# A change to a kernel

A Trainium2 kernel in raw Bass. Each change is traced through the code before it is run; then its result is given, and at the end why.

## The inputs

The reference program's inputs, by name, type and shape:

~~~text
x: float32 [16, 128, 128]
ctx_1024: float32 [16, 128, 128]
L0_xattn_Wq: float32 [128, 128]
L0_xattn_bq: float32 [128]
L0_xattn_Wk: float32 [128, 128]
L0_xattn_bk: float32 [128]
L0_xattn_Wv: float32 [128, 128]
L0_xattn_bv: float32 [128]
L0_xattn_Wo: float32 [128, 128]
L0_xattn_bo: float32 [128]
L0_ffn_router_w: float32 [128, 8]
L0_ffn_router_b: float32 [8]
L0_ffn_w1: float32 [8, 128, 1024]
L0_ffn_b1: float32 [8, 1024]
L0_ffn_w2: float32 [8, 512, 128]
L0_ffn_b2: float32 [8, 128]
~~~

## The kernel

This version passes the check below.

~~~python
import concourse.bass as bass
from concourse import mybir
from contextlib import ExitStack
B = 16
S = 128
D = 128
HEADS = 16
HD = D // HEADS
E = 8
F = 512
PAIRS = B // 2
TOKENS = B * S
TILES = TOKENS // S + E - 1
TOKEN_COL, EXPERT_COL = 2 * D, 2 * D + 1
WIDTH = 2 * D + 2
NO_TOKEN = 2 * TOKENS
FIRST = 4
PARTS = 3
SLOTS = 6
ROWS = SLOTS * HD
DEPTH = 64
HALF = HEADS // 2
EPS = 1e-5
def xattn_ffn(nc, x, ctx_in, columns, row_vectors, w1, b1, w2, b2, out):
    f32, bf16, f16 = mybir.dt.float32, mybir.dt.bfloat16, mybir.dt.float16
    i32, u32 = mybir.dt.int32, mybir.dt.uint32
    ALU = mybir.AluOpType
    ACT = mybir.ActivationFunctionType
    X = mybir.AxisListType.X
    qk_dram = nc.dram_tensor("qk_stacked", (PAIRS, 2, ROWS, 2, HALF, 2 * S), bf16).ap()
    tiles_dram = nc.dram_tensor("tile_rows", (TILES * S, WIDTH), f32).ap()
    with ExitStack() as stack:
        def sb(name, shape, dt=f32):
            return stack.enter_context(nc.sbuf_tensor(name, shape, dt))
        def sem(name):
            return stack.enter_context(nc.semaphore(name))
        ident = sb("ident", [128, 128])
        ident_bf = sb("ident_bf", [128, 128], bf16)
        below = sb("below", [128, 128], bf16)
        ones_bf = sb("ones_bf", [128, 128], bf16)
        ones = sb("ones", [128, 128])
        pick = sb("pick", [128, HEADS], bf16)
        number = sb("number", [128, E])
        token_no = sb("token_no", [128, 2], i32)
        empty = sb("empty", [128, WIDTH])
        eps = sb("eps", [128, 1])
        power = sb("power", [128, B])
        columns_sb = sb("columns_sb", [128, 4 * D + E + 3])
        wq_sb, wk_sb, wv_sb, wo_sb = (columns_sb[:, k * D:(k + 1) * D] for k in range(4))
        rw_sb = columns_sb[:, 4 * D:4 * D + E]
        bq_sb, bk_sb, bv_sb = (columns_sb[:, 4 * D + E + k:4 * D + E + k + 1] for k in range(3))
        row_vectors_sb = sb("row_vectors_sb", [128, D + E])
        bo_sb, rb_sb = row_vectors_sb[:, 0:D], row_vectors_sb[:, D:D + E]
        w1_sb = sb("w1_sb", [128, E * 2 * F])
        b1_sb = sb("b1_sb", [128, E * 2 * F])
        w2_sb = sb("w2_sb", [128, E * F])
        b2_sb = sb("b2_sb", [128, E * D])
        x_all = sb("x_all", [128, B, D])
        ctx_all = sb("ctx_all", [128, B, D])
        v_all = sb("v_all", [128, B, D])
        xb_all = x_all
        bv_cols = sb("bv_cols", [128, 128])
        obias = sb("obias", [128, D])
        stats1 = sb("stats1", [128, B, 6])
        mv1 = sb("mv1", [128, B, 2])
        var1 = sb("var1", [128, B])
        rstd1 = sb("rstd1", [128, B])
        staged = [sb(f"staged{u}", [128, 4, D]) for u in range(2)]
        stagedT = [sb(f"stagedT{u}", [128, 4 * S]) for u in range(2)]
        qkf = [sb(f"qkf{u}", [128, 2, 2 * S]) for u in range(2)]
        resid = [sb(f"resid{u}", [128, 2, 2 * S]) for u in range(2)]
        high = [sb(f"high{u}", [128, 2, 2 * S], bf16) for u in range(2)]
        parts = [sb(f"parts{u}", [128, 2 * SLOTS, 2 * S], bf16) for u in range(2)]
        qk = [sb(f"qk{c}", [128, 2, HALF, 2 * S], bf16) for c in range(2)]
        rowmax = [sb(f"rowmax{u}", [128, HEADS]) for u in range(2)]
        maxres = [sb(f"maxres{u}", [128, HEADS]) for u in range(2)]
        maxparts = [sb(f"maxparts{u}", [128, 2, 8, HALF], bf16) for u in range(2)]
        maxT = [sb(f"maxT{u}", [128, S], bf16) for u in range(2)]
        probsT = [sb(f"probsT{f}", [128, 4 * S]) for f in range(4)]
        vpad = [sb(f"vpad{u}", [128, HEADS, 32]) for u in range(2)]
        oT = sb("oT", [128, 4 * S])
        rsum = sb("rsum", [128, HEADS])
        att = sb("att", [128, HEADS, HD])
        attT = sb("attT", [128, S])
        rows = sb("rows", [128, 4, WIDTH])
        x2 = [sb(f"x2_{u}", [128, D]) for u in range(2)]
        stats2 = sb("stats2", [128, 6])
        mv2 = [sb(f"mv2{u}", [128, 2]) for u in range(2)]
        var2 = [sb(f"var2{u}", [128, 1]) for u in range(2)]
        rstd2 = [sb(f"rstd2{u}", [128, 1]) for u in range(2)]
        x2T = sb("x2T", [128, S])
        logits = sb("logits", [128, 2, E])
        top = sb("top", [128, 2, 8])
        topi = sb("topi", [128, 2, 8], u32)
        onehot = sb("onehot", [128, 2, E], bf16)
        seen = sb("seen", [128, E], bf16)
        filled = sb("filled", [128, E])
        current = sb("current", [128, E])
        another = sb("another", [128, E])
        origin = sb("origin", [128, E])
        handed_out = sb("handed_out", [128, 1])
        counts = sb("counts", [128, 3 * E])
        short = sb("short", [128, E])
        one_more = sb("one_more", [128, E])
        jump = sb("jump", [128, E])
        added = [sb(f"added{k}", [128, 4 + E]) for k in range(4)]
        grown = sb("grown", [128, E])
        in_new = sb("in_new", [128, 2, E])
        place = sb("place", [128, 2, E])
        zero = sb("zero", [128, 2], u32)
        place_at = sb("place_at", [128, 2], u32)
        numbers = [sb(f"numbers{q}", [128, 1], u32) for q in range(4)]
        expert = [sb(f"expert{q}", [1, 1], u32) for q in range(4)]
        got = [sb(f"got{q}", [128, WIDTH]) for q in range(4)]
        gotT = [sb(f"gotT{u}", [128, S]) for u in range(2)]
        up = [sb(f"up{u}", [128, F]) for u in range(2)]
        gate = [sb(f"gate{u}", [128, F]) for u in range(2)]
        sig = [sb(f"sig{u}", [128, F]) for u in range(2)]
        hid, hidT = ([ctx_all[:, k + 4 * u:k + 4 * u + 4, :].rearrange("t b d -> t (b d)") for u in range(2)]
                     for k in (0, 8))
        base = [sb(f"base{q}", [128, D]) for q in range(4)]
        final = [sb(f"final{q}", [128, D]) for q in range(4)]
        bank = [stack.enter_context(nc.psum_tensor(f"bank{n}", [128, 512], f32)) for n in range(8)]
        in_x_first, in_x_rest, in_ctx, in_w, in_ffn = sem("in_x_first"), sem("in_x_rest"), sem("in_ctx"), sem("in_w"), sem("in_ffn")
        consts = sem("consts")
        x_var, x_rstd = sem("x_var"), sem("x_rstd")
        obias_mm, bv_ready, obias_ready, xb_ready = sem("obias_mm"), sem("bv_ready"), sem("obias_ready"), sem("xb_ready")
        staged_ok, T_mm, T_ok = sem("staged_ok"), sem("T_mm"), sem("T_ok")
        P_mm, V_mm = sem("P_mm"), sem("V_mm")
        qkf_ok, high_ok, v_ok = sem("qkf_ok"), sem("high_ok"), sem("v_ok")
        resid_ok, parts_ok = sem("resid_ok"), sem("parts_ok")
        qk_out = [sem("qk_out0"), sem("qk_out1")]
        qk_in = sem("qk_in")
        a_mm, max_ok, maxparts_ok, maxT_mm, maxT_ok = (
            sem(n) for n in ("a_mm", "max_ok", "maxparts_ok", "maxT_mm", "maxT_ok"))
        b_mm, probs_ok, vpad_ok, pv_mm, oT_ok, o_mm, att_ok, attT_mm, attT_ok, wo_mm = (
            sem(n) for n in ("b_mm", "probs_ok", "vpad_ok", "pv_mm", "oT_ok", "o_mm", "att_ok",
                             "attT_mm", "attT_ok", "wo_mm"))
        x2_var, x2_rstd, x2n_ok, x2T_mm, x2T_ok, lg_mm, lg_read = (
            sem(n) for n in ("x2_var", "x2_rstd", "x2n_ok", "x2T_mm", "x2T_ok", "lg_mm", "lg_read"))
        onehot_ok, rank_mm, rank_read, meta_ok, wo_read, row_ok, onehot_read, eps_added = (
            sem(n) for n in ("onehot_ok", "rank_mm", "rank_read", "meta_ok", "wo_read", "row_ok", "onehot_read", "eps_added"))
        tiles_empty = sem("tiles_empty")
        placed = [sem("placed0"), sem("placed1")]
        loaded = [sem(f"loaded{q}") for q in range(4)]
        scattered = [sem(f"scattered{q}") for q in range(4)]
        gotT_mm, gotT_ok, h_mm, gate_ok, up_ok, sig_ok, hid_ok, hidT_mm, hidT_ok, y_mm, base_ok, final_ok = (
            sem(n) for n in ("gotT_mm", "gotT_ok", "h_mm", "gate_ok", "up_ok", "sig_ok", "hid_ok",
                             "hidT_mm", "hidT_ok", "y_mm", "base_ok", "final_ok"))
        expert_ok = sem("expert_ok")
        N_IN_FFN = 3 * E + 1
        def wait(eng, s, value):
            if isinstance(value, int) and value <= 0:
                return
            eng.wait_ge(s, value)
        def before(b, n):
            return not isinstance(b, int) or b >= n
        def run_front(eng, ahead, step, depth=1, before_last=lambda: None):
            for k in range(depth):
                ahead(k, k % 2)
            for k in range(2):
                ahead(k + depth, (k + depth) % 2)
                step(k, k % 2, 0)
            steady = (PAIRS - depth) // 2
            with eng.Fori(1, steady) as i:
                for u in range(2):
                    ahead(2 * i + u + depth, (u + depth) % 2)
                    step(2 * i + u, u, i)
            for k in range(2 * steady, PAIRS):
                if k + depth < PAIRS:
                    ahead(k + depth, (k + depth) % 2)
                if k == PAIRS - 1:
                    before_last()
                step(k, k % 2, k // 2)
        def slot(slot_fn, b):
            slot_fn(b, b // 2, b % 2, b // 2 % 2, 0 <= b < B, b + 1 < B, 1 <= b <= B, 2 <= b <= B + 1,
                    b % 2 == 0 and b >= 4)
        def run_slots(eng, slot_fn):
            for b in range(6):
                slot(slot_fn, b)
            with eng.Fori(0, (B - 8) // 4) as i:
                for k in range(6, 10):
                    slot_fn(4 * i + k, 2 * i + k // 2, k % 2, k // 2 % 2, True, True, True, True, k % 2 == 0)
            for b in range(B - 2, B + 3):
                slot(slot_fn, b)
        def run_tiles(eng, step_fn):
            def peeled(j):
                step_fn(j, j // 4, j % 4, lambda k: 0 <= j + k < TILES)
            for j in range(4):
                peeled(j)
            with eng.Fori(1, (TILES - 3) // 4) as i:
                for q in range(4):
                    step_fn(4 * i + q, i, q, lambda k: True)
            for j in range(4 * ((TILES - 3) // 4), TILES + 2):
                peeled(j)
        block = stack.enter_context(nc.Block())
        @block.sync
        def _(sp):
            sp.dma_start(x_all[:, 0:FIRST, :], x[0:FIRST, :, :].rearrange("b t d -> t b d")).then_inc(in_x_first, 16)
            sp.dma_start(x_all[:, FIRST:B, :], x[FIRST:B, :, :].rearrange("b t d -> t b d")).then_inc(in_x_rest, 16)
            def write_parts(pair, u):
                sp.wait_ge(parts_ok, 2 * pair + 2)
                dst = qk_dram[bass.ds(pair, 1), :, :, :, :, :].rearrange(
                    "o q (r d) p i t -> (d p i) (o q r) t", r=SLOTS)
                sp.dma_start(dst, parts[u][:, :, :]).then_inc(qk_out[u], 16)
            def load_qk(pair, c):
                for h in range(2):
                    src = qk_dram[bass.ds(pair, 1), :, :, h, :, :].rearrange("o q k i t -> k (o q) (i t)")
                    dst = qk[c][64 * h:64 * h + ROWS, :, :, :].rearrange("k q i t -> k q (i t)")
                    sp.dma_start(dst, src).then_inc(qk_in, 16)
            def load_expert(e):
                sp.dma_start(w1_sb[:, bass.ds(e * (2 * F), 2 * F)],
                             w1[bass.ds(e, 1), :, :].rearrange("o p f -> (o p) f")).then_inc(in_ffn, 16)
                sp.dma_start(w2_sb[:, bass.ds(e * F, F)].rearrange("p (c d) -> p c d", d=D),
                             w2[bass.ds(e, 1), :, :].rearrange("o (c p) d -> p (o c) d", p=128)
                             ).then_inc(in_ffn, 16)
                sp.dma_start(b1_sb[:, bass.ds(e * (2 * F), 2 * F)],
                             b1[bass.ds(e, 1), :].rearrange("o f -> (o f)").partition_broadcast(128)
                             ).then_inc(in_ffn, 16)
            sp.wait_ge(consts, 1)
            sp.dma_start(tiles_dram.rearrange("(j s) w -> s j w", s=S),
                         empty[:, :].unsqueeze(1).to_broadcast([S, TILES, WIDTH])).then_inc(tiles_empty, 16)
            for pair in range(4):
                write_parts(pair, pair % 2)
            load_qk(0, 0)
            with sp.Fori(2, PAIRS // 2) as i:
                for u in range(2):
                    write_parts(2 * i + u, u)
            sp.wait_ge(qk_in, 32)
            load_qk(1, 1)
            for u in range(2):
                sp.wait_ge(qk_out[u], 16 * (PAIRS // 2))
            def slot_fn(b, p, u, c, now, nxt, prev, prev2, route):
                if now and u == 0 and not (isinstance(p, int) and p in (0, PAIRS - 1)):
                    sp.wait_ge(qk_in, 32 * (p + 1))
                    wait(sp, b_mm, 4 * b)
                    load_qk(p + 1, 1 - c)
                if now and u == 1:
                    load_expert(p)
                if isinstance(b, int) and b == B - 1:
                    sp.dma_start(b2_sb[:, :], b2.partition_broadcast(128)).then_inc(in_ffn, 16)
            run_slots(sp, slot_fn)
            def load_tile(j, q):
                sp.dma_start(got[q][:, :], tiles_dram[bass.ds(j * S, S), :]).then_inc(loaded[q], 16)
            for k in range(2):
                sp.wait_ge(placed[k], 16 * PAIRS)
            for q in range(3):
                load_tile(q, q)
            def step_fn(j, i, q, has):
                if has(3):
                    wait(sp, gotT_mm, j)
                    wait(sp, base_ok, j)
                    load_tile(j + 3, (q + 3) % 4)
            run_tiles(sp, step_fn)
        @block.gpsimd
        def _(pool):
            g = nc.gpsimd
            g.memset(ident[:, :], 0.0)
            g.memset(power[:, :], -0.5)
            g.memset(empty[:, :], 0.0)
            pool.drain()
            g.affine_select(out=ident[:, :], in_=ident[:, :], compare_op=ALU.not_equal, fill=1.0,
                            base=0, pattern=[[-1, 128]], channel_multiplier=1)
            g.memset(ones[:, :], 1.0)
            pool.drain()
            g.memset(empty[:, TOKEN_COL:TOKEN_COL + 1].bitcast(u32), NO_TOKEN).then_inc(consts, 1)
            def rstd_of_x(k, lo, hi):
                pool.wait_ge(x_var, k + 1)
                g.tensor_scalar(var1[:, lo:hi], mv1[:, lo:hi, 1], EPS, None, ALU.add)
                pool.drain()
                g.tensor_tensor(rstd1[:, lo:hi], var1[:, lo:hi], power[:, lo:hi], ALU.pow).then_inc(x_rstd, 1)
            rstd_of_x(0, 0, FIRST)
            g.memset(ones_bf[:, :], 1.0)
            g.memset(pick[:, :], 0.0)
            g.memset(eps[:, :], EPS)
            g.memset(seen[:, :], 0.0)
            for t in (filled, current, handed_out, *added):
                g.memset(t[:, :], 0.0)
            g.memset(zero[:, :], 0)
            for u in range(2):
                g.memset(maxparts[u][:, :, :, :], 0.0)
                g.memset(vpad[u][:, :, :], 0.0)
            pool.drain()
            g.affine_select(out=below[:, :], in_=ones_bf[:, :], compare_op=ALU.is_gt, fill=0.0,
                            base=0, pattern=[[1, 128]], channel_multiplier=-1)
            g.iota(number[:, :], pattern=[[1, E]], base=0, channel_multiplier=0,
                   allow_small_or_imprecise_dtypes=True)
            g.iota(token_no[:, :], pattern=[[S, 2]], base=0, channel_multiplier=1)
            for u in range(2):
                g.memset(vpad[u][:, :, HD:HD + 1], 1.0)
            rstd_of_x(1, FIRST, B)
            for h in range(2):
                for a in range(PARTS):
                    half = pick[:, HALF * h:HALF * (h + 1)]
                    g.affine_select(out=half, in_=half, compare_op=ALU.not_equal,
                                    fill=-1.0, base=-(64 * h + HALF * a),
                                    pattern=[[-1, HALF]], channel_multiplier=1)
                    pool.drain()
            g.tensor_copy(ident_bf[:, :], ident[:, :]).then_inc(consts, 1)
            with pool.Fori(0, PAIRS // 2) as i:
                for u in range(2):
                    pair = 2 * i + u
                    pool.wait_ge(high_ok, pair + 1)
                    g.tensor_tensor(resid[u][:, :, :], qkf[u][:, :, :], high[u][:, :, :],
                                    ALU.subtract).then_inc(resid_ok, 1)
            pool.wait_ge(obias_ready, 1)
            pool.wait_ge(v_ok, PAIRS)
            def hand_out(p):
                ranks = counts[:, 0:2 * E].rearrange("t (k e) -> t k e", k=2)
                over_pair = lambda a: a[:, :].unsqueeze(1).to_broadcast([128, 2, E])
                pool.wait_ge(rank_read, p - 1)
                g.tensor_tensor(short[:, :], counts[:, 2 * E:3 * E], filled[:, :], ALU.subtract)
                g.tensor_tensor(in_new[:, :, :], ranks, over_pair(filled), ALU.subtract)
                g.tensor_tensor(place[:, :, :], ranks, over_pair(current), ALU.add)
                pool.drain()
                g.tensor_scalar(one_more[:, :], short[:, :], 0.0, float(S), ALU.is_gt, ALU.mult)
                g.tensor_scalar(another[:, :], short[:, :], float(S), float(S), ALU.is_gt, ALU.mult)
                pool.drain()
                g.tensor_scalar(in_new[:, :, :], in_new[:, :, :], 0.0, None, ALU.is_ge)
                g.tensor_tensor(added[0][:, 4:], one_more[:, :], another[:, :], ALU.add)
                g.tensor_scalar(grown[:, :], short[:, :], 0.0, None, ALU.is_gt)
                pool.drain()
                g.tensor_tensor(added[1][:, 4:], added[0][:, 4:], added[0][:, 3:3 + E], ALU.add)
                g.tensor_tensor(filled[:, :], filled[:, :], added[0][:, 4:], ALU.add)
                pool.drain()
                g.tensor_tensor(added[2][:, 4:], added[1][:, 4:], added[1][:, 2:2 + E], ALU.add)
                g.tensor_tensor(origin[:, :], filled[:, :], current[:, :], ALU.add)
                pool.drain()
                g.tensor_tensor(added[3][:, 4:], added[2][:, 4:], added[2][:, 0:E], ALU.add)
                g.tensor_scalar(origin[:, :], origin[:, :], handed_out[:, 0:1], None, ALU.subtract)
                pool.drain()
                g.tensor_tensor(jump[:, :], added[3][:, 4:], origin[:, :], ALU.subtract)
                g.tensor_tensor(handed_out[:, :], handed_out[:, :], added[3][:, 3 + E:4 + E], ALU.add)
                pool.drain()
            def find_places(p):
                over_pair = lambda a: a[:, :].unsqueeze(1).to_broadcast([128, 2, E])
                g.tensor_tensor(in_new[:, :, :], in_new[:, :, :], over_pair(jump), ALU.mult)
                g.tensor_tensor(grown[:, :], grown[:, :], jump[:, :], ALU.mult)
                pool.drain()
                g.tensor_tensor(place[:, :, :], place[:, :, :], in_new[:, :, :], ALU.add)
                g.tensor_tensor(current[:, :], current[:, :], grown[:, :], ALU.add)
                pool.drain()
                g.tensor_tensor(place[:, :, :], place[:, :, :], onehot[:, :, :], ALU.mult).then_inc(onehot_read, 1)
                for n in (4, 2, 1):
                    pool.drain()
                    if n == 1:
                        pool.wait_ge(meta_ok, p - 1)
                        pool.wait_ge(row_ok, 2 * (p - 1))
                    g.tensor_tensor(place[:, :, 0:n], place[:, :, 0:n], place[:, :, n:2 * n], ALU.add)
            def scatter_rows(q, c):
                pool.drain()
                g.tensor_copy(place_at[:, :].unsqueeze(2), place[:, :, 0:1])
                pool.drain()
                for k in range(2):
                    g.indirect_dma_start(tiles_dram[:, :], bass.IndirectOffsetOnAxis(place_at[:, k:k + 1], 0),
                                         rows[:, 2 * c + k, :], None).then_inc(placed[k], 16)
            def slot_fn(b, p, u, c, now, nxt, prev, prev2, route):
                if nxt:
                    wait(pool, pv_mm, 4 * b)
                    g.tensor_copy(vpad[1 - u][:, :, 0:HD],
                                  v_all[:, bass.ds(b + 1, 1), :].rearrange("k o (h c) -> k (o h) c", h=HEADS)
                                  ).then_inc(vpad_ok, 1)
                if now:
                    xb = xb_all[:, bass.ds(b, 1), :].rearrange("t o d -> t (o d)")
                    g.tensor_tensor(xb, xb, obias[:, :], ALU.add).then_inc(xb_ready, 1)
                if route:
                    hand_out(p)
                if prev:
                    w = 1 - u
                    pool.wait_ge(x2_var, b)
                    g.tensor_tensor(var2[w][:, :], mv2[w][:, 1:2], eps[:, :], ALU.add).then_inc(eps_added, 1)
                    pool.wait_ge(eps_added, b)
                    g.tensor_tensor(rstd2[w][:, :], var2[w][:, :], power[:, 0:1], ALU.pow).then_inc(x2_rstd, 1)
                if route:
                    find_places(p)
                    scatter_rows(p - 2, c)
            slot(slot_fn, -1)
            pool.wait_ge(tiles_empty, 16)
            run_slots(pool, slot_fn)
            pool.wait_ge(in_ffn, 16 * N_IN_FFN)
            def note_expert(j, i, q, used):
                pool.wait_ge(loaded[q], 16 * (i + 1))
                wait(pool, y_mm, used)
                g.tensor_tensor(expert[q][:, :], got[q][0:1, EXPERT_COL:WIDTH].bitcast(u32), zero[0:1, 0:1],
                                ALU.add).then_inc(expert_ok, 1)
            note_expert(0, 0, 0, 0)
            def step_fn(j, i, q, has):
                if has(1):
                    note_expert(j + 1, i + (q + 1) // 4, (q + 1) % 4, j - 2)
                if has(0):
                    wait(pool, scattered[q], 16 * i)
                    pool.wait_ge(expert_ok, j + 1)
                    g.tensor_tensor(numbers[q][:, :], got[q][:, TOKEN_COL:EXPERT_COL].bitcast(u32), zero[:, 0:1],
                                    ALU.add)
                    e = pool.value_load(got[q][0:1, EXPERT_COL:WIDTH].bitcast(i32), min_val=0, max_val=E - 1)
                    wait(pool, base_ok, j - 1)
                    wait(pool, final_ok, j - 1)
                    g.tensor_tensor(base[q][:, :], got[q][:, 0:D], b2_sb[:, bass.ds(e * D, D)],
                                    ALU.add).then_inc(base_ok, 1)
                elif has(-2):
                    pool.wait_ge(final_ok, j - 1)
                if has(-2):
                    k = (q - 2) % 4
                    g.indirect_dma_start(out, bass.IndirectOffsetOnAxis(numbers[k][:, :], 0),
                                         final[k][:, :], None, bounds_check=TOKENS - 1,
                                         oob_is_err=False).then_inc(scattered[k], 16)
            run_tiles(pool, step_fn)
            for q in range(4):
                pool.wait_ge(scattered[q], 16 * ((TILES - q + 3) // 4))
        @block.scalar
        def _(act):
            a = nc.scalar
            act.dma_start(columns_sb[:, :], columns).then_inc(in_w, 16)
            act.dma_start(row_vectors_sb[:, :], row_vectors.partition_broadcast(128)).then_inc(in_w, 16)
            act.dma_start(ctx_all[:, :, :], ctx_in.rearrange("b t d -> t b d")).then_inc(in_ctx, 16)
            act.wait_ge(in_x_first, 16)
            a.copy(var2[0][:, :], x_all[:, 0, 0:1])
            act.wait_ge(in_w, 32)
            def evac_T(pair, u):
                act.wait_ge(T_mm, pair + 1)
                wait(act, V_mm, pair - 1)
                a.copy(stagedT[u][:, :], bank[u][:, :]).then_inc(T_ok, 1)
            def evac_P(pair, u, half):
                act.wait_ge(P_mm, pair + 1)
                wait(act, resid_ok, pair - 1)
                a.activation(qkf[u][:, 0, :], bank[2 + u][:, 0:2 * S], ACT.Identity, bias=bq_sb[:, 0:1])
                a.activation(qkf[u][:, 1, :], bank[2 + u][:, 2 * S:4 * S], ACT.Identity,
                             bias=bk_sb[:, 0:1]).then_inc(qkf_ok, 1)
                act.wait_ge(qkf_ok, pair + 1)
                wait(act, parts_ok, 2 * pair - 2)
                a.copy(high[u][:, :, :], qkf[u][:, :, :]).then_inc(high_ok, 1)
                act.wait_ge(V_mm, pair + 1)
                a.copy(v_all[:, bass.ds(2 * pair, 2), :].rearrange("k b d -> k (b d)"),
                       bank[4 + u][:, 0:2 * D]).then_inc(v_ok, 1)
            def slot_fn(b, p, u, c, now, nxt, prev, prev2, route):
                def exps(f):
                    act.wait_ge(b_mm, 4 * b + f + 1)
                    wait(act, pv_mm, 4 * b + f - 3)
                    a.activation(probsT[f][:, :], bank[2 + f % 2][:, :], ACT.Exp,
                                 scale=float(HD) ** -0.5).then_inc(probs_ok, 1)
                if now:
                    for f in range(4):
                        exps(f)
                if prev2:
                    act.wait_ge(wo_read, b - 1)
                    if before(b, 6):
                        act.wait_ge(placed[u], 16 * (p - 2))
                    a.copy(rows[:, 2 * (1 - c) + u, 0:D], x2[u][:, :]).then_inc(row_ok, 1)
                    act.wait_ge(x2T_mm, b - 1)
                    wait(act, lg_mm, b - 2)
                    a.copy(x2T[:, :], bank[7][:, 0:S]).then_inc(x2T_ok, 1)
                if prev:
                    act.wait_ge(attT_mm, b)
                    wait(act, wo_mm, b - 1)
                    a.copy(attT[:, :], bank[6][:, 0:S]).then_inc(attT_ok, 1)
                if nxt:
                    act.wait_ge(maxT_mm, b + 2)
                    a.copy(maxT[1 - u][:, :], bank[7][:, 0:S // 2].bitcast(bf16)).then_inc(maxT_ok, 1)
                if now:
                    act.wait_ge(pv_mm, 4 * b + 4)
                    wait(act, o_mm, b)
                    a.copy(oT[:, :], bank[4][:, :]).then_inc(oT_ok, 1)
            run_front(act, evac_T, evac_P)
            slot(slot_fn, -1)
            run_slots(act, slot_fn)
            def step_fn(j, i, q, has):
                u = q % 2
                if has(1):
                    act.wait_ge(gotT_mm, j + 2)
                    wait(act, h_mm, j)
                    a.copy(gotT[1 - u][:, :], bank[6][:, 0:S]).then_inc(gotT_ok, 1)
                if has(0):
                    act.wait_ge(gate_ok, j + 1)
                    wait(act, hid_ok, j - 1)
                    a.activation(sig[u][:, :], gate[u][:, :], ACT.Sigmoid).then_inc(sig_ok, 1)
                if has(-1):
                    act.wait_ge(hidT_mm, j)
                    wait(act, y_mm, j - 2)
                    a.copy(hidT[1 - u][:, :], bank[5 - u][:, :]).then_inc(hidT_ok, 1)
            act.wait_ge(gotT_mm, 1)
            a.copy(gotT[0][:, :], bank[6][:, 0:S]).then_inc(gotT_ok, 1)
            run_tiles(act, step_fn)
        @block.vector
        def _(dve):
            v = nc.vector
            for c in range(2):
                v.memset(qk[c][:, :, :, :], 0.0)
            for landed, batches in ((in_x_first, range(FIRST)), (in_x_rest, range(FIRST, B))):
                dve.wait_ge(landed, 16)
                for b in batches:
                    v.bn_stats(stats1[:, b, :], x_all[:, b, :])
                dve.drain()
                for b in batches:
                    last = v.bn_aggr(mv1[:, b, :], stats1[:, b, :])
                last.then_inc(x_var, 1)
            dve.wait_ge(consts, 1)
            dve.wait_ge(in_w, 32)
            v.tensor_scalar(bv_cols[:, :], ones[:, :], bv_sb[:, 0:1], None, ALU.mult).then_inc(bv_ready, 1)
            dve.wait_ge(in_ctx, 16)
            dve.wait_ge(x_rstd, 1)
            def stage(pair, u):
                wait(dve, T_mm, pair - 1)
                if isinstance(pair, int) and 2 * pair == FIRST:
                    dve.wait_ge(x_rstd, 2)
                for k in range(2):
                    b = bass.ds(2 * pair + k, 1)
                    v.tensor_scalar(staged[u][:, k, :], x_all[:, b, :].rearrange("t o d -> t (o d)"),
                                    mv1[:, b, 0:1].rearrange("t o d -> t (o d)"), rstd1[:, b],
                                    ALU.subtract, ALU.mult)
                v.tensor_copy(staged[u][:, 2:4, :], ctx_all[:, bass.ds(2 * pair, 2), :]).then_inc(staged_ok, 1)
            def split(pair, u, half):
                s = parts[u]
                dve.wait_ge(high_ok, pair + 1)
                wait(dve, qk_out[u], 16 * half)
                v.tensor_copy(s[:, 1:6:2, :], high[u][:, 0:1, :].to_broadcast([128, 3, 2 * S]))
                v.tensor_copy(s[:, 6:9, :], high[u][:, 1:2, :].to_broadcast([128, 3, 2 * S]))
                dve.wait_ge(resid_ok, pair + 1)
                v.tensor_copy(s[:, 0:10:9, :], resid[u][:, :, :])
                dve.drain()
                v.tensor_tensor(s[:, 2:12:9, :], resid[u][:, :, :], s[:, 0:10:9, :], ALU.subtract
                                ).then_inc(parts_ok, 1)
                v.tensor_copy(s[:, 4:11:6, :], s[:, 0:10:9, :]).then_inc(parts_ok, 1)
            def slot_fn(b, p, u, c, now, nxt, prev, prev2, route):
                w = 1 - u
                def maxes(f):
                    dve.wait_ge(a_mm, 4 * b + f + 5)
                    v.tensor_reduce(rowmax[w][:, 4 * f:4 * f + 4],
                                    bank[f % 2][:, :].rearrange("t (j k) -> t j k", j=4), X, ALU.max
                                    ).then_inc(max_ok, 1)
                if nxt:
                    maxes(0)
                    maxes(1)
                if prev:
                    dve.wait_ge(o_mm, b)
                    o = bank[5][:, :].rearrange("t (h c) -> t h c", c=32)
                    v.reciprocal(rsum[:, :], o[:, :, HD])
                if prev:
                    dve.drain()
                    wait(dve, attT_mm, b - 1)
                    v.tensor_tensor(att[:, :, :], o[:, :, 0:HD],
                                    rsum[:, :].unsqueeze(2).to_broadcast([128, HEADS, HD]),
                                    ALU.mult).then_inc(att_ok, 1)
                if nxt:
                    maxes(2)
                if prev2:
                    dve.wait_ge(x2_rstd, b - 1)
                    if before(b, 6):
                        dve.wait_ge(placed[u], 16 * (p - 2))
                    v.tensor_scalar(rows[:, 2 * (1 - c) + u, D:2 * D], x2[u][:, :], mv2[u][:, 0:1], rstd2[u][:, 0:1],
                                    ALU.subtract, ALU.mult).then_inc(x2n_ok, 1)
                if nxt:
                    maxes(3)
                if route:
                    dve.wait_ge(rank_mm, p - 1)
                    v.tensor_copy(counts[:, :], bank[6][:, 0:3 * E]).then_inc(rank_read, 1)
                mp = maxparts[w]
                top_in = rowmax[w][:, :].rearrange("t (p i) -> t p i", p=2)
                res = maxres[w][:, :].rearrange("t (p i) -> t p i", p=2)
                meta = rows[:, 2 * c:2 * c + 2, :]
                dve.drain()
                if nxt:
                    v.tensor_copy(mp[:, :, 0, :], top_in)
                if route:
                    v.tensor_tensor(seen[:, :], seen[:, :], onehot[:, 0, :], ALU.add)
                dve.drain()
                if nxt:
                    v.tensor_tensor(res, top_in, mp[:, :, 0, :], ALU.subtract)
                if route:
                    v.tensor_tensor(seen[:, :], seen[:, :], onehot[:, 1, :], ALU.add)
                    v.tensor_copy(meta[:, :, TOKEN_COL:EXPERT_COL].bitcast(u32), token_no[:, :].unsqueeze(2))
                dve.drain()
                if nxt:
                    v.tensor_copy(mp[:, :, 1, :], res)
                if route:
                    v.tensor_copy(meta[:, :, EXPERT_COL:WIDTH].bitcast(u32), topi[:, :, 0:1]).then_inc(meta_ok, 1)
                    v.tensor_scalar(token_no[:, :], token_no[:, :], 2 * S, None, ALU.add)
                if nxt:
                    dve.drain()
                    v.tensor_tensor(mp[:, :, 2, :], res, mp[:, :, 1, :], ALU.subtract).then_inc(maxparts_ok, 1)
                if prev:
                    wait(dve, row_ok, b - 2)
                    dve.wait_ge(wo_mm, b)
                    dve.wait_ge(xb_ready, b)
                    v.tensor_tensor(x2[w][:, :], bank[6][:, 0:D],
                                    xb_all[:, bass.ds(b - 1, 1), :].rearrange("t o d -> t (o d)"), ALU.add
                                    ).then_inc(wo_read, 1)
                if prev2:
                    dve.wait_ge(lg_mm, b - 1)
                    v.tensor_tensor(logits[:, u, :], bank[5][:, 0:E], rb_sb[:, :], ALU.add).then_inc(lg_read, 1)
                dve.drain()
                if prev:
                    v.bn_stats(stats2[:, :], x2[w][:, :])
                if prev2 and u == 1:
                    for k in range(2):
                        v.max(top[:, k, :], logits[:, k, :])
                dve.drain()
                if prev:
                    v.bn_aggr(mv2[w][:, :], stats2[:, :]).then_inc(x2_var, 1)
                if prev2 and u == 1:
                    for k in range(2):
                        v.max_index(topi[:, k, :], top[:, k, :], logits[:, k, :])
                    dve.drain()
                    wait(dve, onehot_read, p - 1)
                    v.tensor_tensor(onehot[:, :, :], number[:, :].unsqueeze(1).to_broadcast([128, 2, E]),
                                    topi[:, :, 0:1].to_broadcast([128, 2, E]), ALU.is_equal
                                    ).then_inc(onehot_ok, 1)
            def first_maxima():
                dve.wait_ge(obias_mm, 1)
                v.tensor_tensor(obias[:, :], bank[6][:, 0:D], bo_sb[:, :], ALU.add).then_inc(obias_ready, 1)
                slot(slot_fn, -1)
            run_front(dve, stage, split, depth=3, before_last=first_maxima)
            run_slots(dve, slot_fn)
            dve.wait_ge(in_ffn, 16 * N_IN_FFN)
            dve.wait_ge(expert_ok, 1)
            def step_fn(j, i, q, has):
                u = q % 2
                if has(0):
                    e = dve.value_load(expert[q][0:1, 0:1].bitcast(i32), min_val=0, max_val=E - 1)
                    dve.wait_ge(h_mm, j + 1)
                    v.tensor_tensor(gate[u][:, :], bank[1 + 2 * u][:, :],
                                    b1_sb[:, bass.ds(e * (2 * F) + F, F)], ALU.add).then_inc(gate_ok, 1)
                    v.tensor_tensor(up[u][:, :], bank[2 * u][:, :],
                                    b1_sb[:, bass.ds(e * (2 * F), F)], ALU.add).then_inc(up_ok, 1)
                if has(-2):
                    k = (q - 2) % 4
                    dve.wait_ge(y_mm, j - 1)
                    dve.wait_ge(base_ok, j - 1)
                    v.tensor_tensor(final[k][:, :], bank[7][:, 0:D], base[k][:, :], ALU.add).then_inc(final_ok, 1)
                if has(0):
                    if has(1):
                        dve.wait_ge(expert_ok, j + 2)
                    dve.wait_ge(sig_ok, j + 1)
                    dve.wait_ge(up_ok, j + 1)
                    wait(dve, hidT_mm, j - 1)
                    v.tensor_tensor(hid[u][:, :], up[u][:, :], sig[u][:, :], ALU.mult).then_inc(hid_ok, 1)
            run_tiles(dve, step_fn)
        @block.tensor
        def _(pe):
            t = nc.tensor
            pe.wait_ge(consts, 1)
            pe.wait_ge(in_w, 32)
            def transposes(pair, u):
                pe.wait_ge(staged_ok, pair + 1)
                wait(pe, T_ok, pair - 1)
                for k in range(4):
                    last = t.transpose(bank[u][:, k * S:(k + 1) * S], staged[u][:, k, :], ident[:, :])
                last.then_inc(T_mm, 1)
            def project(pair, u, half):
                pe.wait_ge(T_ok, pair + 1)
                wait(pe, qkf_ok, pair - 1)
                t.matmul(bank[2 + u][:, 0:2 * S], wq_sb[:, :], stagedT[u][:, 0:2 * S], start=True, stop=True)
                t.matmul(bank[2 + u][:, 2 * S:4 * S], wk_sb[:, :], stagedT[u][:, 2 * S:4 * S],
                         start=True, stop=True).then_inc(P_mm, 1)
                wait(pe, v_ok, pair - 1)
                for k in range(2):
                    last = t.matmul(bank[4 + u][:, k * D:(k + 1) * D], stagedT[u][:, (2 + k) * S:(3 + k) * S],
                                    wv_sb[:, :], start=True, stop=True)
                last.then_inc(V_mm, 1)
            def slot_fn(b, p, u, c, now, nxt, prev, prev2, route):
                w = 1 - u
                this_qk = qk[c][:, :, :, u * S:(u + 1) * S]
                next_qk = qk[c if u == 0 else 1 - c][:, :, :, w * S:(w + 1) * S]
                def scores_for_max(f):
                    if f == 0 and u == 1:
                        pe.wait_ge(qk_in, 32 * (p + 2))
                    wait(pe, max_ok, 4 * b + f + 3)
                    lo = 64 * (f // 2)
                    for j in range(4):
                        i = 4 * (f % 2) + j
                        last = t.matmul(bank[f % 2][:, j * S:(j + 1) * S], next_qk[lo:lo + DEPTH, 0, i, :],
                                        next_qk[lo:lo + DEPTH, 1, i, :], start=True, stop=True)
                    last.then_inc(a_mm, 1)
                def scores_T(f):
                    if f == 0:
                        pe.wait_ge(maxT_ok, b + 1)
                    wait(pe, probs_ok, 4 * b + f - 1)
                    lo = 64 * (f // 2)
                    for j in range(4):
                        i = 4 * (f % 2) + j
                        dst = bank[2 + f % 2][:, j * S:(j + 1) * S]
                        t.matmul(dst, this_qk[lo:lo + DEPTH, 1, i, :], this_qk[lo:lo + DEPTH, 0, i, :],
                                 start=True, stop=False)
                        last = t.matmul(dst, pick[:, 4 * f + j:4 * f + j + 1].to_broadcast([128, S]), maxT[u][:, :],
                                        start=False, stop=True)
                    last.then_inc(b_mm, 1)
                def times_v(f):
                    pe.wait_ge(probs_ok, 4 * b + f + 1)
                    if f == 0:
                        pe.wait_ge(vpad_ok, b + 1)
                    for j in range(4):
                        last = t.matmul(bank[4][32 * j:32 * j + 32, f * S:(f + 1) * S], vpad[u][:, 4 * f + j, :],
                                        probsT[f][:, j * S:(j + 1) * S], start=True, stop=True)
                    last.then_inc(pv_mm, 1)
                def back_to_queries():
                    pe.wait_ge(oT_ok, b)
                    wait(pe, lg_read, b - 2)
                    for f in range(4):
                        last = t.transpose(bank[5][:, f * S:(f + 1) * S], oT[:, f * S:(f + 1) * S], ident[:, :])
                    last.then_inc(o_mm, 1)
                def ranks():
                    pe.wait_ge(onehot_ok, p - 1)
                    if prev:
                        pe.wait_ge(wo_read, b - 1)
                    r = bank[6]
                    t.matmul(r[:, 0:E], below[:, :], onehot[:, 0, :], start=True, stop=False)
                    t.matmul(r[:, 0:E], ones_bf[:, :], seen[:, :], start=False, stop=True)
                    t.matmul(r[:, E:2 * E], below[:, :], onehot[:, 1, :], start=True, stop=False)
                    t.matmul(r[:, E:2 * E], ones_bf[:, :], onehot[:, 0, :], start=False, stop=False)
                    t.matmul(r[:, E:2 * E], ones_bf[:, :], seen[:, :], start=False, stop=True)
                    for k in range(2):
                        t.matmul(r[:, 2 * E:3 * E], ones_bf[:, :], onehot[:, k, :], start=(k == 0), stop=False)
                    t.matmul(r[:, 2 * E:3 * E], ones_bf[:, :], seen[:, :], start=False, stop=True
                             ).then_inc(rank_mm, 1)
                if now:
                    scores_T(0)
                if nxt:
                    scores_for_max(0)
                if now:
                    scores_T(1)
                if nxt:
                    scores_for_max(1)
                if prev:
                    back_to_queries()
                if nxt:
                    scores_for_max(2)
                if now:
                    scores_T(2)
                if nxt:
                    scores_for_max(3)
                if now:
                    times_v(0)
                if route:
                    ranks()
                if now:
                    scores_T(3)
                    times_v(1)
                if prev2:
                    pe.wait_ge(x2n_ok, b - 1)
                    t.transpose(bank[7][:, 0:S], rows[:, 2 * (1 - c) + u, D:2 * D], ident[:, :]).then_inc(x2T_mm, 1)
                if now:
                    times_v(2)
                if prev:
                    pe.wait_ge(att_ok, b)
                    wait(pe, wo_read, b - 1)
                    if route:
                        pe.wait_ge(rank_read, p - 1)
                    t.transpose(bank[6][:, 0:S], att[:, :, :].rearrange("t h c -> t (h c)"),
                                ident[:, :]).then_inc(attT_mm, 1)
                if prev2:
                    pe.wait_ge(x2T_ok, b - 1)
                    if not prev:
                        pe.wait_ge(lg_read, b - 2)
                    t.matmul(bank[5][:, 0:E], x2T[:, :], rw_sb[:, :], start=True, stop=True).then_inc(lg_mm, 1)
                if nxt:
                    pe.wait_ge(maxparts_ok, b + 2)
                    t.transpose(bank[7][:, 0:S // 2].bitcast(bf16), maxparts[w][:, :, :, :].rearrange(
                        "t p a i -> t (p a i)"), ident_bf[:, :]).then_inc(maxT_mm, 1)
                if now:
                    times_v(3)
                if prev:
                    pe.wait_ge(attT_ok, b)
                    t.matmul(bank[6][:, 0:D], attT[:, :], wo_sb[:, :], start=True, stop=True).then_inc(wo_mm, 1)
            run_front(pe, transposes, project)
            pe.wait_ge(bv_ready, 1)
            t.matmul(bank[6][:, 0:D], bv_cols[:, :], wo_sb[:, :], start=True, stop=True).then_inc(obias_mm, 1)
            pe.wait_ge(T_ok, PAIRS)
            pe.wait_ge(consts, 2)
            slot(slot_fn, -1)
            pe.wait_ge(qkf_ok, PAIRS)
            pe.wait_ge(v_ok, PAIRS)
            pe.wait_ge(obias_ready, 1)
            run_slots(pe, slot_fn)
            pe.wait_ge(in_ffn, 16 * N_IN_FFN)
            def tile_T(j, q, i):
                pe.wait_ge(loaded[q], 16 * (i + 1))
                t.transpose(bank[6][:, 0:S], got[q][:, D:2 * D], ident[:, :]).then_inc(gotT_mm, 1)
            tile_T(0, 0, 0)
            pe.wait_ge(expert_ok, 1)
            def step_fn(j, i, q, has):
                u = q % 2
                if has(0):
                    e = pe.value_load(expert[q][0:1, 0:1].bitcast(i32), min_val=0, max_val=E - 1)
                    pe.wait_ge(gotT_ok, j + 1)
                    wait(pe, up_ok, j - 1)
                    for k in range(2):
                        last = t.matmul(bank[2 * u + k][:, :], gotT[u][:, :],
                                        w1_sb[:, bass.ds(e * (2 * F) + k * F, F)], start=True, stop=True)
                    last.then_inc(h_mm, 1)
                if has(1):
                    tile_T(j + 1, (q + 1) % 4, i + (q + 1) // 4)
                if has(-2):
                    e2 = pe.value_load(expert[(q - 2) % 4][0:1, 0:1].bitcast(i32), min_val=0, max_val=E - 1)
                    pe.wait_ge(hidT_ok, j - 1)
                    wait(pe, final_ok, j - 2)
                    for c in range(4):
                        last = t.matmul(bank[7][:, 0:D], hidT[u][:, c * 128:(c + 1) * 128],
                                        w2_sb[:, bass.ds(e2 * F + c * D, D)], start=(c == 0), stop=(c == 3))
                    last.then_inc(y_mm, 1)
                if has(1):
                    pe.wait_ge(expert_ok, j + 2)
                if has(-1):
                    pe.wait_ge(hid_ok, j)
                    for c in range(4):
                        last = t.transpose(bank[5 - u][:, c * 128:(c + 1) * 128],
                                           hid[1 - u][:, c * 128:(c + 1) * 128], ident[:, :])
                    last.then_inc(hidT_mm, 1)
            run_tiles(pe, step_fn)
def kernel(x, ctx_1024, L0_xattn_Wq, L0_xattn_bq, L0_xattn_Wk, L0_xattn_bk, L0_xattn_Wv, L0_xattn_bv,
           L0_xattn_Wo, L0_xattn_bo, L0_ffn_router_w, L0_ffn_router_b, L0_ffn_w1, L0_ffn_b1, L0_ffn_w2,
           L0_ffn_b2):
    import numpy as np
    import concourse.bacc as bacc
    from concourse.bass_utils import run_bass_kernel_spmd
    order = np.arange(D).reshape(HEADS, HD).T.reshape(-1)
    arrays = {
        "x": x, "ctx": ctx_1024,
        "columns": np.concatenate(
            [np.asarray(L0_xattn_Wq)[order].T, np.asarray(L0_xattn_Wk)[order].T, np.asarray(L0_xattn_Wv).T,
             np.asarray(L0_xattn_Wo).T, np.asarray(L0_ffn_router_w), np.asarray(L0_xattn_bq)[order, None],
             np.asarray(L0_xattn_bk)[order, None], np.asarray(L0_xattn_bv)[:, None]], axis=1),
        "row_vectors": np.concatenate([np.asarray(L0_xattn_bo), np.asarray(L0_ffn_router_b)]),
        "w1": L0_ffn_w1, "b1": L0_ffn_b1,
        "w2": L0_ffn_w2, "b2": np.asarray(L0_ffn_b2).reshape(-1),
    }
    arrays = {n: np.ascontiguousarray(a) for n, a in arrays.items()}
    nc = bacc.Bacc("TRN2", target_bir_lowering=False, num_devices=1)
    args = [nc.dram_tensor(n, a.shape, mybir.dt.from_np(a.dtype), kind="ExternalInput").ap()
            for n, a in arrays.items()]
    out = nc.dram_tensor("out", (TOKENS, D), mybir.dt.float32, kind="ExternalOutput").ap()
    xattn_ffn(nc, *args, out)
    r = run_bass_kernel_spmd(nc, [arrays], core_ids=[0])
    return r.results[0]["out"].reshape(B, S, D)
~~~

## The check

Each version is built for the chip and then run in the instruction-level simulator with its race detector on. The run must end, and the outputs must be finite and agree with the reference within bounds. A version can fail by a data race, a semaphore race, a deadlock, NaN or inf, wrong values, a read of memory that it has not written, or a refusal by the build. The simulator fills memory that was never written with NaN and refuses most reads of bytes that still belong to an earlier tile.

## Change 1, to the kernel above

~~~diff
--- before.py
+++ after.py
@@ -70,7 +70,10 @@
         qkf = [sb(f"qkf{u}", [128, 2, 2 * S]) for u in range(2)]
         resid = [sb(f"resid{u}", [128, 2, 2 * S]) for u in range(2)]
         high = [sb(f"high{u}", [128, 2, 2 * S], bf16) for u in range(2)]
-        parts = [sb(f"parts{u}", [128, 2 * SLOTS, 2 * S], bf16) for u in range(2)]
+        def parts(u, half):
+            words = 2 * SLOTS * S
+            return (w1_sb, b1_sb)[u][:, bass.ds(half * words, words)].bitcast(bf16).rearrange(
+                "k (s t) -> k s t", s=2 * SLOTS)
         qk = [sb(f"qk{c}", [128, 2, HALF, 2 * S], bf16) for c in range(2)]
         rowmax = [sb(f"rowmax{u}", [128, HEADS]) for u in range(2)]
         maxres = [sb(f"maxres{u}", [128, HEADS]) for u in range(2)]
@@ -198,11 +201,11 @@
         def _(sp):
             sp.dma_start(x_all[:, 0:FIRST, :], x[0:FIRST, :, :].rearrange("b t d -> t b d")).then_inc(in_x_first, 16)
             sp.dma_start(x_all[:, FIRST:B, :], x[FIRST:B, :, :].rearrange("b t d -> t b d")).then_inc(in_x_rest, 16)
-            def write_parts(pair, u):
+            def write_parts(pair, u, half):
                 sp.wait_ge(parts_ok, 2 * pair + 2)
                 dst = qk_dram[bass.ds(pair, 1), :, :, :, :, :].rearrange(
                     "o q (r d) p i t -> (d p i) (o q r) t", r=SLOTS)
-                sp.dma_start(dst, parts[u][:, :, :]).then_inc(qk_out[u], 16)
+                sp.dma_start(dst, parts(u, half)).then_inc(qk_out[u], 16)
             def load_qk(pair, c):
                 for h in range(2):
                     src = qk_dram[bass.ds(pair, 1), :, :, h, :, :].rearrange("o q k i t -> k (o q) (i t)")
@@ -221,11 +224,11 @@
             sp.dma_start(tiles_dram.rearrange("(j s) w -> s j w", s=S),
                          empty[:, :].unsqueeze(1).to_broadcast([S, TILES, WIDTH])).then_inc(tiles_empty, 16)
             for pair in range(4):
-                write_parts(pair, pair % 2)
+                write_parts(pair, pair % 2, pair // 2)
             load_qk(0, 0)
             with sp.Fori(2, PAIRS // 2) as i:
                 for u in range(2):
-                    write_parts(2 * i + u, u)
+                    write_parts(2 * i + u, u, i)
             sp.wait_ge(qk_in, 32)
             load_qk(1, 1)
             for u in range(2):
@@ -509,9 +512,8 @@
                                     ALU.subtract, ALU.mult)
                 v.tensor_copy(staged[u][:, 2:4, :], ctx_all[:, bass.ds(2 * pair, 2), :]).then_inc(staged_ok, 1)
             def split(pair, u, half):
-                s = parts[u]
+                s = parts(u, half)
                 dve.wait_ge(high_ok, pair + 1)
-                wait(dve, qk_out[u], 16 * half)
                 v.tensor_copy(s[:, 1:6:2, :], high[u][:, 0:1, :].to_broadcast([128, 3, 2 * S]))
                 v.tensor_copy(s[:, 6:9, :], high[u][:, 1:2, :].to_broadcast([128, 3, 2 * S]))
                 dve.wait_ge(resid_ok, pair + 1)
~~~

### Trace

1. The hunks, in diff order.
 - Hunk 1: the `parts` tiles (two of [128, 12, 256] bf16) become a function `parts(u, half)`, a bf16 view of `w1_sb` (u=0) or `b1_sb` (u=1) at word `half*1536`.
 - Hunk 2: `write_parts` takes `half` and reads `parts(u, half)`. It still waits `parts_ok` and raises `qk_out[u]` by 16.
 - Hunk 3: the callers pass `pair // 2`, or `i` in the `Fori`.
 - Hunk 4: `split` writes `parts(u, half)`, and `wait(dve, qk_out[u], 16 * half)` is removed.

2. Shape and bounds. `words = 2*6*128 = 1536` fp32 words is 6144 bytes, or 3072 bf16, which is 12 x 256. With half = 0..3 the last view ends at word 6144. `w1_sb` and `b1_sb` each hold 8*2*512 = 8192 words, so all views are inside and disjoint. SBUF use falls by 2*6144 bytes per partition. A view starts at a multiple of 6144 bytes, so bf16 alignment holds. The views stay in SBUF with the partition in dim 0.

3. Do writer and reader agree on `half`? Vector runs `run_front` with depth 3.
 - k=0,1 call `step(k, k % 2, 0)`.
 - `steady = (8-3)//2 = 2`, so `Fori(1, 2)` gives pairs 2,3 with half 1.
 - The tail k=4..7 gives half 2,2,3,3.
 - The sync queue uses 0,0,1,1 for pairs 0..3, then `Fori(2, 4)` gives halves 2 and 3.
 
 They agree for every pair. The view at a register offset goes through `bitcast` and `rearrange`. The offset is a multiple of whole words, so a bf16 offset of twice that value exists. The printed code shows no rule against it; how the builder scales it is not printed.

4. Are the bytes read before being written? `split` fills slots 1,3,5 from high q and 6,7,8 from high k. It fills 0 and 9 by `0:10:9`, 2 and 11 by `2:12:9`, and 4 and 10 by `4:11:6`. That is all twelve. The `dve.drain()` stands between the write of slots 0,9 and their reads, as before. Both final instructions increment `parts_ok`, and the store waits for `2*pair+2`. The source is complete before each store.

5. Does the expert load overwrite a part still being read? `load_expert(0)` is first issued at slot b=1, writing words 0..1023 of `w1_sb` and `b1_sb`. Before `run_slots` the sync queue runs `sp.wait_ge(qk_out[u], 16 * (PAIRS // 2))`, that is 64 on each semaphore. Four stores of 16 feed each one, so 64 is reached only when all four have landed. The Vector writes precede those stores through `parts_ok`. This reuse is closed by that wait. Engine readers of the weights wait `in_ffn` at `16 * 25 = 400` later.

6. The removed wait had two possible jobs. The first was protecting the old two-buffer source from being rewritten by `split(2)` while store 0 read it. With a distinct view per pair, that job is gone: pair 2 writes words 1536..3071 while store 0 reads 0..1535.

7. The second possible job: who orders the stores to `qk_dram` before the loads from it? The sync queue's order is `write_parts` for pairs 0,1,2,3, then `load_qk(0, 0)`. `load_qk` has no wait of its own. It reads `qk_dram` at pair 0, both q and k, in two DMAs for h=0,1. Store 0 writes exactly that pair and raises `qk_out[0]`.
 
 In the earlier version the chain was indirect. `split(2, 0, 1)` waited `qk_out[0] >= 16` before its increments took `parts_ok` to 6. The sync queue waited for 6 before store 2 and thus before `load_qk(0, 0)`. So store 0 had landed.

8. The same chain in the changed version: `parts_ok >= 6` now implies `high_ok >= 3`, `resid_ok >= 3` and Vector's writes. Could one of those carry completion of store 0? `high_ok` comes from Scalar, which waits `P_mm`, `resid_ok`, `qkf_ok`, `parts_ok` and `V_mm`. `resid_ok` comes from GpSimd, which waits `high_ok`. The tensor queue waits `T_ok`, `staged_ok`, `qkf_ok` and `v_ok`. None names `qk_out`. A search of all waits leaves only the pair `sp.wait_ge(qk_out[u], 64)`, which stands after both early loads. Nothing orders store 0 with `load_qk(0, 0)`.

9. Does being on one queue help? The Trainium skill's DMA page, under "Two DMAs through the same engine are not ordered", states that a DMA reading what an earlier DMA writes can see stale data even on the same engine and queue. It says the author must wait for the full completion semaphore before issuing the second. Issue order therefore closes nothing. The three later stores may give time in practice but they are no ordering.

10. Pair 1: `sp.wait_ge(qk_in, 32)` waits for the two loads of pair 0, then `load_qk(1, 1)` reads pair 1. Store 1 raises `qk_out[1]`. Formerly `split(3, 1, 1)` waited `qk_out[1] >= 16` and `parts_ok >= 8` carried that to the sync queue. That wait is gone too. Loads of pairs 2 onward follow the 64-waits and are ordered.

11. Semaphores: several stores can now be in flight on one `qk_out[u]`. The only surviving waits ask for 64, the sum of all four increments, so no partial mix can satisfy one. There is no ambiguity there. No cycle is added either: the change removes a wait, and the others keep their values.

12. Weighing. The aliasing of `w1_sb` and `b1_sb` holds by step 5, and the indices hold by steps 2 to 4. The first fault met is the store of `qk_dram` pair 0 against `load_qk(0, 0)`. The missing order exists on every schedule, whether or not the values come out stale. The forecast is that the race detector reports a data race on `qk_dram`; a build objection to the register-offset `bitcast` is a small remaining possibility.

Verdict before the run: it fails with a data race (chance of passing: 4 in 100).

### Result

The version failed with a data race.

~~~text
RaceCondition: Single-core race (core 0)
READ(qk_stacked) without proper synchronization with prior op WRITE(qk_stacked) that updates qk_out0 to 16, but this READ only waited on qk_out0 >= 0. Both are SDMA packets (numbered per (queue, engine) ring, over the whole run, in the order their producers registered them): prior is packets on HWDGE queue of SP (qSPDynamicHW) engines 0,1,2,3,4,5,6,7,8,9,10,11,12,13,14,15 (#3 on engine 0); current is packets on HWDGE queue of SP (qSPDynamicHW) engines 0,1,2,3,4,5,6,7,8,9,10,11,12,13,14,15 (#7 on engine 0): the two DMAs spray these bytes over their engines differently (or the simulator does not [cut]
Prior Instruction I-57 :  SP DMACopy wait:S[parts_ok]>=2 out=[dt.bfloat16@qk_stacked_set:[[256, 128], [32768, 12], [1, 256]]] in=[dt.bfloat16@w1_sb_set:[[16384, 128], [256, 12], [1, 256]]] queue=qSPDynamicHW mode=Copy oob_is_err=True cce_op=AluOpType.bypass single_packet=False ant_dge_precooked=True  update:S[qk_out0]+=16
Current Instruction I-64 :  SP DMACopy out=[dt.bfloat16@qk0_set:[[4096, 48], [2048, 2], [1, 2048]]] in=[dt.bfloat16@qk_stacked_set:[[4096, 48], [196608, 2], [1, 2048]]] queue=qSPDynamicHW mode=Copy oob_is_err=True cce_op=AluOpType.bypass single_packet=False ant_dge_precooked=True  update:S[qk_in]+=16
~~~

## Trying a fix

Steps 7 and 8 found this: I-57 is store 0, which raises `qk_out0` to 16, and I-64 is a read of `load_qk(0, 0)`, which waited for `qk_out0 >= 0`. The message is cut after that.

~~~diff
--- before.py
+++ after.py
@@ -226,4 +226,5 @@
             for pair in range(4):
                 write_parts(pair, pair % 2, pair // 2)
+            sp.wait_ge(qk_out[0], 32)
             load_qk(0, 0)
             with sp.Fori(2, PAIRS // 2) as i:
@@ -231,7 +232,7 @@
                     write_parts(2 * i + u, u, i)
             sp.wait_ge(qk_in, 32)
-            load_qk(1, 1)
             for u in range(2):
                 sp.wait_ge(qk_out[u], 16 * (PAIRS // 2))
+            load_qk(1, 1)
             def slot_fn(b, p, u, c, now, nxt, prev, prev2, route):
                 if now and u == 0 and not (isinstance(p, int) and p in (0, PAIRS - 1)):
~~~

Stores 0 and 2 are both issued before the first load, so only 32 rules out a mix of their increments. Before `load_qk(1, 1)` all four stores per semaphore count to 64. No cycle appears: `first_maxima` precedes `split(7)` but needs only pair 0, whose load waits for stores 0 and 2. The remaining risk is the register-offset `bitcast`, whose later pairs the stopped run may not have reached; that looks small. Chance of passing: 91 in 100.

The patched version passed the check.

The run confirms that the two orderings together satisfy the check; neither hunk was tested alone, and the patched version was not run on a chip. The patch cures the fault and keeps the aliased views. It adds more order than needed: `load_qk(0, 0)` also waits for store 2, and `load_qk(1, 1)` for the last stores of both semaphores, so those overlaps are given up. The code shows no further early load to mend.

## Why change 1 failed

The deciding rule is on the Trainium skill's DMA page: one engine and queue do not order a DMA's read after an earlier DMA's write of the same bytes, so the issuer waits for the first one's full completion count. Before the change, the Vector wait in `split`, carried to SP by `parts_ok`, did this for both early loads besides guarding the buffer. The chip is exposed too: q and k may be read stale. Not run.

The trace in hindsight. Steps 7 and 8 decided it, with the rule in step 9. Recounted, these hold: 1536 words per view, last end 6144 of 8192, halves 0,0,1,1,2,2,3,3, 64 on each `qk_out[u]`, and `in_ffn` 400. Step 11 holds for the waits that survived, but a new wait for 16 before `load_qk(0, 0)`, with store 2 already issued, would have met the partial mix; hence 32. The build doubt left in steps 3 and 12, a `bitcast` of a register-offset view, is settled: the program was built, and the patched version, which keeps those views, passed.

To carry over. When a buffer-reuse wait on a DMA's completion is removed because the source is no longer reused, check whether that wait also ordered the DMA's write of its destination before a later read or write of those bytes, even by a DMA on the same queue.
